# A change to a kernel

A Trainium2 kernel in raw Bass. Each change is traced through the code before it is run; then its result is given, and at the end why.

## The inputs

From the reference program:

~~~python
kernel_name = 'mk_sandwich_d1_jaxref_r8_2a0493'
~~~

The reference program's inputs, by name, type and shape:

~~~text
L0_attn_x: float32 [4, 512, 256]
L0_attn_Wq: float32 [2048, 256]
L0_attn_Wkv: float32 [256, 256]
L0_attn_Wkvh: float32 [32, 256]
L0_attn_Wg: float32 [32, 256]
L0_attn_Wout: float32 [256, 2048]
L0_ffn_router: float32 [256, 8]
L0_ffn_w_up_gate: float32 [8, 256, 352]
L0_ffn_w_down: float32 [8, 176, 256]
L0_ffn_shared_w_up_gate: float32 [256, 1408]
L0_ffn_shared_w_down: float32 [704, 256]
~~~

## The kernel

This version passes the check below. Parts that the changes do not touch are left out, as marked.

~~~python
from contextlib import ExitStack
import numpy as np
import concourse.bass as bass
from concourse import mybir
F32 = mybir.dt.float32
F32R = mybir.dt.float32r
BF16 = mybir.dt.bfloat16
U32 = mybir.dt.uint32
ALU = mybir.AluOpType
ACT = mybir.ActivationFunctionType
AX = mybir.AxisListType
P = 128
EPS = 1e-5
# ... lines 14 to 23 left out
def decoder_layer(nc, x, wq, w0, wout, cos_t, sin_t, ident, causal, before, iota8,
                  router, w_up, w_dn, sw_up, sw_dn, out, dims):
    B, SEQ, H, D, E, NE, NS, CAP, HID, SHID = dims
    T = B * SEQ
    TILES = T // P
    TPB = SEQ // P
    EO = E // P
# ... lines 31 to 33 left out
    SCALE = float(1.0 / np.sqrt(D))
    WCH = 4
# ... lines 36 to 56 left out
    kvh_dram = nc.dram_tensor("kvh_rows", [B * 2 * H, SEQ], F32).ap()
# ... lines 58 to 60 left out
    x_v = x.rearrange("(b t p) e -> b p t e", p=P, t=TPB)
    out_v = out.rearrange("(b t p) e -> b p t e", p=P, t=TPB)
    with ExitStack() as ctx:
        def sem(name):
            return ctx.enter_context(nc.semaphore(name))
        ps = [ctx.enter_context(nc.psum_tensor(f"ps{i}", [P, 512], F32)) for i in range(8)]
# ... lines 67 to 71 left out
        KB = 1024
        SLAB = 207 * KB
        ctx.enter_context(nc.sbuf_tensor("slab", [P, SLAB // 4], F32))
        def place(name, at, shape, dt=F32):
            return nc.alloc_sbuf_tensor_at(name, [P] + list(shape), dt, offset=slab0 + at)
        X_AT, XT_HI, XT_LO, Y_AT = 0, 16 * KB, 32 * KB, 48 * KB
        R1 = 64 * KB
        R2 = R1 + 40 * KB
        PT_AT = R2 + 72 * KB
        ROPE = PT_AT + 10 * KB
        SW0 = ROPE + 4 * KB
        small_at = [SW0 + EO * 2 * PART[0] * 4]
        def small(name, shape, dt=F32):
            size = int(np.prod(shape)) * (2 if dt == BF16 else 4)
            at = small_at[0]
            small_at[0] += -(-size // 32) * 32
            assert small_at[0] <= SLAB
            return place(name, at, shape, dt)
        x_sb = place("x_sb", X_AT, [TILES, E])
        xt_hi = place("xt_hi", XT_HI, [EO, T], F32R)
        xt_lo = place("xt_lo", XT_LO, [EO, T], F32R)
        y_back = place("y_back", XT_HI, [EO, T])
        y_sb = place("y_sb", Y_AT, [TILES, E])
        q_sw = place("q_sw", Y_AT, [SEQ])
        q_cos = place("q_cos", Y_AT + 2 * KB, [SEQ])
# ... lines 97 to 102 stand in the diff
        kt = place("kt", R1 + 32 * KB, [T])
        wo_hi = place("wo_hi", R2, [H, E], F32R)
        wo_lo = place("wo_lo", R2 + 16 * KB, [H, E], F32R)
        wo_raw = place("wo_raw", R2 + 16 * KB, [H, E])
        vp = place("vp", R2 + 32 * KB, [TILES, D])
        q_lo = place("q_lo", R2 + 40 * KB, [2, SEQ], F32R)
        k_lo = place("k_lo", R2 + 44 * KB, [2, SEQ], F32R)
        prob = place("prob", R2 + 48 * KB, [2, PACKED])
        inv_row = place("inv_row", R2 + 58 * KB, [2, SEQ])
        o_t = place("o_t", R2 + 62 * KB, [SEQ])
        o_hi = place("o_hi", R2 + 64 * KB, [2, SEQ], F32R)
        o_lo = place("o_lo", R2 + 68 * KB, [2, SEQ], F32R)
# ... lines 115 to 128 stand in the diff
        after = [R1 + 20 * KB]
# ... lines 130 to 176 left out
        id_f = small("id_f", [P])
        causal_row = small("causal_row", [SEQ])
        zeros = small("zeros", [E])
        vcol = small("vcol", [TPB, B * H])
        stats = small("stats", [TILES, 6])
        mv = small("mv", [TILES, 2])
# ... lines 183 to 188 stand in the diff
        rt_hi, rt_lo = (small(n, [EO, 32], F32R) for n in ("rt_hi", "rt_lo"))
        before_b, ones_b = (small(n, [P], BF16) for n in ("before_b", "ones_b"))
        iota_sb = small("iota_sb", [NE])
# ... lines 192 to 195 left out
        gap, egap, den = (small(n, [TILES]) for n in ("gap", "egap", "den"))
        cw, pos, keep = (small(n, [2, TILES]) for n in ("cw", "pos", "keep"))
        at_in, at_out = (small(n, [2, TILES], U32) for n in ("at_in", "at_out"))
# ... lines 199 to 210 stand in the diff
        gate_psum, gate_copied, v_psum = sem("gate_psum"), sem("gate_copied"), sem("v_psum")
        v_ready = sem("v_ready")
        f_ready, hc_ready, vcol_psum, vcol_ready = sem("f_ready"), sem("hc_ready"), sem("vcol_psum"), sem("vcol_ready")
        wq_hi_ready, wq_ready, wo_hi_ready, wo_ready = (
            sem("wq_hi_ready"), sem("wq_ready"), sem("wo_hi_ready"), sem("wo_ready"))
        q_psum, q_swapped, q_cos_ready, q_sin_ready, q_sum_ready, q_hi_ready, q_ready = (
            sem("q_psum"), sem("q_swapped"), sem("q_cos_ready"), sem("q_sin_ready"), sem("q_sum_ready"),
            sem("q_hi_ready"), sem("q_ready"))
        kh_scaled, kh_hi_ready, kh_ready = sem("kh_scaled"), sem("kh_hi_ready"), sem("kh_ready")
# ... lines 220 to 251 left out
        def tok(b):
            return slice(b * SEQ, (b + 1) * SEQ)
        def head(i):
            return i % H
        def batch(i):
            return i // H
# ... lines 258 to 261 left out
        def wq_part(h):
            return h // WCH if h < WQ_FIRST else h - WQ_FIRST + 2
        def wq_head(i):
            return i + WQ_FIRST if i + WQ_FIRST < H else None
# ... lines 266 to 272 left out
        def xg_src(bank):
            return ps[2][:, 0:EO * P].rearrange("p (o n) -> p o n", o=EO) if bank == 2 else ps[bank][:]
# ... lines 275 to 284 stand in the diff
        LOGIT_BANKS = [(4, 5, 3), (6,)]
# ... lines 286 to 295 left out
        def three_pass(pe, psum, w_hi, w_lo, m_hi, m_lo):
            for o in range(EO):
                for j, (w, m) in enumerate(((w_hi, m_hi), (w_hi, m_lo), (w_lo, m_hi))):
                    last = pe.matmul(psum, w(o), m(o), start=(o == 0 and j == 0),
                                     stop=(o == EO - 1 and j == 2))
            return last
# ... lines 302 to 310 stand in the diff
            sp.dma_start(iota_sb[:], iota8).then_inc(consts_in, 16)
            sp.dma_start(rt_raw[:], router).then_inc(consts_in, 16)
            sp.dma_start(before_f[:], before).then_inc(consts_in, 16)
            for c in range(1, WC):
                sp.dma_start(wq_raw[:, c * WCH:(c + 1) * WCH, :].rearrange("p h (o d) -> p h o d", o=EO),
                             wq[c * WCH:(c + 1) * WCH].rearrange("h p o d -> p h o d")).then_inc(wq_in[c], 16)
                if c == 1:
                    for d in range(WC):
# ... lines 319 to 325 stand in the diff
                    sp.wait_ge(kh_ready, i - 1)
                row = batch(i) * 2 * H + head(i)
                sp.dma_start(kh_row[:, i % 2, :], kvh_dram[row:row + 1, :].to_broadcast([P, SEQ])) \
                    .then_inc(kh_row_in[i % 2], 16)
# ... lines 330 to 340 left out
            def load_shared(part):
                for n, a, at, p_, a2, at2, w in RUNS:
                    if p_ == part:
                        wide, wide2 = min(P, SHID - a * P), SHW[part][a2]
                        src = sw_up[n][:, :, 2 * P * a:2 * P * a + 2 * wide].rearrange("p o (k w) -> p o k w", k=2)
# ... lines 346 to 358 stand in the diff
                    if i == 4:
                        sp.wait_ge(zeros_made, 1)
# ... lines 361 to 401 left out
            for t0, t1 in LAST_LN:
                b = t0 // TPB
                if b < B - 1:
                    sp.wait_ge(out_ready["pool"], t1)
                else:
                    sp.wait_ge(out_ready["dve"], t1 - (B - 1) * TPB)
                sp.dma_start(out_v[b, :, t0 - b * TPB:t1 - b * TPB, :], y_sb[:, t0:t1, :]).then_inc(stored, 16)
# ... lines 409 to 440 stand in the diff
                         wq_raw[:, h0:h1, :].rearrange("p h n -> p (h n)")).then_inc(wq_hi_ready, 1)
# ... lines 442 to 473 stand in the diff
                for k in groups:
                    tiles = S_BANKS[k]
# ... lines 476 to 484 left out
            def first_turned(i):
# ... lines 486 to 488 left out
                col = batch(i) * H + head(i)
# ... lines 490 to 501 stand in the diff
            def head_of_output(i):
# ... lines 503 to 505 left out
                act.copy(o_hi[:, i % 2, :], o_t[:]).then_inc(o_hi_ready, 1)
# ... lines 507 to 522 left out
            def logits_copied(g):
                act.wait_ge(logit_psum, g + 1)
# ... lines 525 to 544 stand in the diff
            for i in range(UNITS):
                if i + 3 < UNITS:
                    swap_q(i + 3)
# ... lines 548 to 553 stand in the diff
                    turned_head(0)
# ... lines 555 to 620 left out
            for n, (t0, t1) in enumerate(LAST_LN):
# ... lines 622 to 626 left out
                for t in range(t0, t1):
                    act.activation(y_sb[:, t, :], y_sb[:, t, :], ACT.Identity, scale=rstd[:, t:t + 1],
                                   bias=out_shift[:, t:t + 1]).then_inc(out_normed, 1)
        @block.tensor
        def _(pe):
# ... lines 632 to 642 stand in the diff
                return three_pass(pe, psum, lambda o: w0_hi[:, o, cols], lambda o: w0_lo[:, o, cols],
                                  lambda o: xt_hi[:, o, tok(b)], lambda o: xt_lo[:, o, tok(b)])
            def gates(b):
# ... lines 646 to 680 stand in the diff
                    pe.wait_ge(q_cos_ready, i)
# ... lines 682 to 688 left out
            def scores(i, groups=range(3)):
# ... lines 690 to 692 left out
                for k in groups:
                    tiles = S_BANKS[k]
                    if i:
                        pe.wait_ge(exp_ready, 3 * (i - 1) + (k + 1))
                    for nt in tiles:
# ... lines 698 to 706 stand in the diff
                for k in groups:
                    if k == 0 and i:
# ... lines 709 to 714 stand in the diff
                        bank, at = pt_slot(mt)
                        for nt in range(mt, NT):
                            src = ROW_AT[nt] + mt * P
# ... lines 718 to 773 left out
            def positions(g):
                pe.wait_ge(chosen_ready, g + 1)
                ts = group_tiles(g)
                dst = ps[TOKEN_BANK[g]][:, POS_AT:POS_AT + (ts.stop - ts.start) * NE]
# ... lines 778 to 797 stand in the diff
                if i + 2 < UNITS:
# ... lines 799 to 801 left out
                    scores(i + 2, [2])
# ... lines 803 to 808 stand in the diff
                    queries(i + 4)
# ... lines 810 to 923 left out
        def _(dve):
            count = [0]
            def done(ins):
                count[0] += 1
                ins.then_inc(dve_c, 1)
                dve.wait_ge(dve_c, count[0])
# ... lines 930 to 933 left out
            for m in (same_expert, same_expert2):
# ... lines 935 to 1003 stand in the diff
            def maxima(i, groups=range(3)):
# ... lines 1005 to 1012 left out
            def rest_turned(i):
# ... lines 1014 to 1016 left out
                for k in (1, 2):
                    dve.wait_ge(pt_psum, 3 * i + (k + 1))
                    for mt in PT_BANKS[k]:
                        bank, at = pt_slot(mt)
                        w = SEQ - mt * P
                        ins = dve.tensor_scalar(pt[:, i % 2, COL_AT[mt]:COL_AT[mt] + w], ps_pt[bank][:, at:at + w],
# ... lines 1023 to 1029 stand in the diff
                dve.wait_ge(o_psum, i + 1)
                dve.wait_ge(inv_row_in[i % 2], 16 * (i // 2 + 1))
# ... lines 1032 to 1034 left out
            def inverses(i):
                dve.wait_ge(exp_ready, 3 * i + 3)
                if i >= 2:
                    dve.wait_ge(inv_stored[i % 2], 16 * (i // 2))
# ... lines 1039 to 1048 stand in the diff
                    .then_inc(wo_ready, 1)
            def take_back(b):
                dve.wait_ge(proj_psum, H * (b + 1))
# ... lines 1052 to 1082 left out
            def rest_of_turned(b):
                for o in range(EO):
                    dve.wait_ge(xt2_hi, b * EO + o + 1)
                    dve.tensor_tensor(xt_lo[:, o, tok(b)], ps[turn_bank(b, o)][:], xt_hi[:, o, tok(b)].bitcast(F32),
                                      ALU.subtract).then_inc(xt2_lo, 1)
            def split_shared(n):
                sw_hi, sw_lo = sw_hl[n]
                dve.wait_ge(sw_in, 16 * EO * RUNS_IN[n])
# ... lines 1091 to 1106 stand in the diff
            for i in range(UNITS):
                if i + 1 < UNITS:
                    inverses(i + 1)
                for b in range(B - 1):
# ... lines 1111 to 1118 left out
                        normalize_y(b, n - 3)
                    if n == 8:
# ... lines 1121 to 1128 stand in the diff
                    cos_q(i + 3)
                rest_turned(i)
# ... lines 1131 to 1141 left out
            def choose(g):
# ... lines 1143 to 1153 left out
                ins = dve.tensor_tensor(gap[:, ts], top[:, ts, 1], top[:, ts, 0], ALU.subtract)
# ... lines 1155 to 1158 left out
                for k in range(2):
                    ins = dve.tensor_tensor(oh[:, k, ts, :], iota_sb[:].unsqueeze(1).to_broadcast([P, nt, NE]),
# ... lines 1161 to 1166 left out
                if g:
                    done(ins)
                    last = group_w[g - 1] - 1
                    ins = dve.tensor_tensor(counts[g][:], counts[g][:],
                                            counts[g - 1][:, :, last:last + 1].to_broadcast([P, NE, nt]), ALU.add)
                ins.then_inc(chosen_ready, 1)
            def find_slots(g):
# ... lines 1174 to 1179 left out
                for k in range(2):
                    ins = dve.tensor_tensor(pos_oh[:, k, ts, :], oh[:, k, ts, :], pos_sb[:, ts, :], ALU.mult)
# ... lines 1182 to 1309 left out
            for t in range((B - 1) * TPB, TILES):
                dve.wait_ge(out_normed, t + 1)
                dve.tensor_tensor(y_sb[:, t, :], x_sb[:, t, :], y_sb[:, t, :], ALU.add).then_inc(out_ready["dve"], 1)
# ... lines 1313 to 1321 stand in the diff
                hs = slice(h0, h1)
                pool.tensor_tensor(wq_lo[:, hs, :, :].rearrange("p h o d -> p (h o d)"),
# ... lines 1324 to 1359 stand in the diff
                    .then_inc(o_lo_ready, 1)
            def add_y(b, half):
                pool.wait_ge(y_n_ready, TPB * b + 2 * half + 2)
                t0 = b * TPB + 2 * half
                xs = x_sb[:, t0:t0 + 2, :].rearrange("p t e -> p (t e)")
                pool.tensor_tensor(xs, xs, y_back[:, half, tok(b)], ALU.add).then_inc(x2_ready, 1)
            def inverse_std2(b, k):
# ... lines 1367 to 1386 stand in the diff
                if i + 3 < UNITS:
                    scale_keys(i + 3)
                    sin_q(i + 3)
                    rotate(i + 3)
                for b in range(B - 1):
# ... lines 1392 to 1394 left out
                    if n == 5 or n == 7:
# ... lines 1396 to 1401 stand in the diff
            pool.wait_ge(slots_cleared, 8 * 16)
# ... lines 1403 to 1444 left out
def kernel(**inputs):
# ... lines 1446 to 1449 left out
    x, wq, wkv, wkvh, wg, wout, router, w_ug, w_dn, sw_ug, sw_dn = (_np.asarray(inputs[n]) for n in (
        "L0_attn_x", "L0_attn_Wq", "L0_attn_Wkv", "L0_attn_Wkvh", "L0_attn_Wg", "L0_attn_Wout", "L0_ffn_router",
        "L0_ffn_w_up_gate", "L0_ffn_w_down", "L0_ffn_shared_w_up_gate", "L0_ffn_shared_w_down"))
    B, SEQ, E = x.shape
    D = wkv.shape[0] // 2
    H = wq.shape[0] // D
    NE, HID = w_dn.shape[:2]
    J = sw_dn.shape[0]
    NS = 2
    EO = E // 128
    CAP = int(_np.ceil(B * SEQ * 2 / NE * 1.25))
# ... lines 1461 to 1469 left out
    tiles = [(i, min(128, SHID - i)) for i in range(0, SHID, 128)]
# ... lines 1471 to 1477 left out
    w0 = _np.concatenate([wkv.T, wkvh.T, wg.T, pad], axis=1)
# ... lines 1479 to 1507 left out
~~~

## The check

Each version is built for the chip and then run in the instruction-level simulator with its race detector on. The run must end, and the outputs must be finite and agree with the reference within bounds. A version can fail by a data race, a semaphore race, a deadlock, NaN or inf, wrong values, a read of memory that it has not written, or a refusal by the build. The simulator fills memory that was never written with NaN and refuses most reads of bytes that still belong to an earlier tile. The race detector takes semaphore waits and drains, with what follows from them, as order. Queue order serves between TensorE's matmuls and transposes, except in the row-tile case below; on another engine it does not order a compute instruction's write after an earlier compute instruction's read, whatever the distance. It also counts as data races, when nothing orders them, two engines on one PSUM bank and 32-partition quadrant, reads included; two matmuls from different row tiles of one tiling mode into one bank and quadrant; and two Pool instructions in which different Q7 cores both read or both write the same 16 partitions, the cores being counted from each operand's start partition. A wait on an engine's compute instruction covers its earlier compute instructions. Most reads of SBUF or PSUM bytes last written under another tensor's name are refused, padding included.

## Change 1, to the kernel above

~~~diff
--- before.py
+++ after.py
@@ -97,6 +97,9 @@
         kh_row = place("kh_row", Y_AT + 4 * KB, [2, SEQ])
         q_hi = place("q_hi", Y_AT + 8 * KB, [2, SEQ], F32R)
         k_hi = place("k_hi", Y_AT + 12 * KB, [2, SEQ], F32R)
+        PLAIN = 2
+        q_rot = place("q_rot", Y_AT + 8 * KB, [PLAIN, SEQ])
+        kh = place("kh", Y_AT + 12 * KB, [PLAIN, SEQ])
         wq_hi = place("wq_hi", R1, [H, EO, D], F32R)
         wq_lo = place("wq_lo", R1 + 16 * KB, [H, EO, D], F32R)
         wq_raw = place("wq_raw", R1 + 16 * KB, [H, EO * D])
@@ -115,14 +118,17 @@
         pt = place("pt", PT_AT, [2, PACKED])
         rope_sb = place("rope_sb", ROPE, [2 * SEQ])
         cos_sb, sin_sb = rope_sb[:, 0:SEQ], rope_sb[:, SEQ:2 * SEQ]
-        xn = place("xn", R2 + 48 * KB, [2, TPB, E])
-        f_t, kvh_t, fcum_t, hc_t, ones_t = (
-            place(n, R2 + 56 * KB + k * 2 * KB, [SEQ])[:, :] for k, n in enumerate(("f_t", "kvh_t", "fcum_t", "hc_t", "ones_t")))
+        xn = place("xn", R1 + 8 * KB, [2, TPB, E])
+        w0_hi = place("w0_hi", R2 + 2 * KB, [EO, 3 * P], F32R)
+        w0_lo = place("w0_lo", R2 + 5 * KB, [EO, 3 * P], F32R)
+        f_t, fcum_t, kvh_t, hc_t = (
+            place(n, R2 + 8 * KB + k * 2 * KB, [SEQ])[:, :] for k, n in enumerate(("f_t", "fcum_t", "kvh_t", "hc_t")))
+        ones_t = place("ones_t", SW0, [SEQ])[:, :]
+        k_sw = place("k_sw", R2 + 42 * KB, [SEQ])
+        k_cos = place("k_cos", R2 + 46 * KB, [SEQ])
         causal_f = place("causal_f", R2 + 66 * KB, [P])
         before_f = place("before_f", R2 + 66 * KB + 512, [P])
         w0_raw = place("w0_raw", R2 + 67 * KB, [EO, 3 * P])
-        w0_hi = place("w0_hi", PT_AT, [EO, 3 * P], F32R)
-        w0_lo = place("w0_lo", PT_AT + 5 * KB, [EO, 3 * P], F32R)
         xn2 = place("xn2", R1, [TILES, E])
         GR = 20
         got = place("got", R1, [GR, E])
@@ -183,6 +189,7 @@
         eps_sb = small("eps_sb", [1])
         std, rstd, shift, var_eps = (small(n, [TILES]) for n in ("std", "rstd", "shift", "var_eps"))
         neg_half = small("neg_half", [TPB])
+        neg_mean = small("neg_mean", [TILES])
         neg_max, row_sum = (small(n, [2, NT]) for n in ("neg_max", "row_sum"))
         row_inv, inv_t = (small(n, [2, NT, SQ]) for n in ("row_inv", "inv_t"))
         rt_raw = small("rt_raw", [EO, 32])
@@ -199,12 +206,14 @@
         id_in, rope_in, consts_in, w0_in = sem("id_in"), sem("rope_in"), sem("consts_in"), sem("w0_in")
         wq_in, wo_in = ([sem(f"{n}{c}") for c in range(WC)] for n in ("wq_in", "wo_in"))
         x_in = [sem(f"x_in{b}") for b in range(B)]
+        x_in_rest = sem("x_in_rest")
         kh_row_in = [sem(f"kh_row_in{r}") for r in range(2)]
         kvh_stored = sem("kvh_stored")
         dve_c = sem("dve_c")
         w0_hi_ready, w0_split, rt_hi_ready, consts_made = (
             sem("w0_hi_ready"), sem("w0_split"), sem("rt_hi_ready"), sem("consts_made"))
         var_ready, std_ready, xn_ready = sem("var_ready"), sem("std_ready"), sem("xn_ready")
+        rstd_ready, xshift_ready = sem("rstd_ready"), sem("xshift_ready")
         xt_psum, xt_hi_ready, xt_lo_ready = sem("xt_psum"), sem("xt_hi_ready"), sem("xt_lo_ready")
         k_psum, k_swapped, k_cos_ready, k_sin_ready, kt_ready = (
             sem("k_psum"), sem("k_swapped"), sem("k_cos_ready"), sem("k_sin_ready"), sem("kt_ready"))
@@ -275,10 +284,9 @@
         def xg_dst(buf, o):
             return buf[:, :, XG_W:CAP] if o is None else buf[:, o, 0:XG_W]
         YO_BANKS = [(0, 2), (2, 2), (4, 1)]
-        def first_turn_bank(b, o):
-            return ((4, 5), (6, 1))[b % 2][o]
-        def gate_bank(b):
-            return 2 + b % 2
+        TURN_BANKS = [(4, 5), (6, 3), (7, 4), (4, 5)]
+        GATE_BANK, KEY_BANK, VALUE_BANK = [2, 4, 5, 6], [1, 5, 6, 7], [7, 6, 7, 4]
+        FACTOR_STEP = 5
         def turn_bank(b, o):
             return (1 if b < B - 1 else 0) + o
         GROUPS = [tuple(range(B - 1)), (B - 1,)]
@@ -302,9 +310,9 @@
         block = ctx.enter_context(nc.Block())
         @block.sync
         def _(sp):
-            sp.dma_start(x_sb[:, 0:TPB, :], x_v[0]).then_inc(x_in[0], 16)
+            sp.dma_start(x_sb[:, 0:2, :], x_v[0, :, 0:2, :]).then_inc(x_in[0], 16)
+            sp.dma_start(w0_raw[:], w0).then_inc(w0_in, 16)
             sp.dma_start(id_f[:], ident).then_inc(id_in, 16)
-            sp.dma_start(w0_raw[:], w0).then_inc(w0_in, 16)
             for b in range(1, B):
                 sp.dma_start(x_sb[:, b * TPB:(b + 1) * TPB, :], x_v[b]).then_inc(x_in[b], 16)
             sp.dma_start(causal_f[:], causal).then_inc(consts_in, 16)
@@ -319,7 +327,7 @@
                         sp.dma_start(wo_raw[:, d * WCH:(d + 1) * WCH, :],
                                      wout[d * WCH:(d + 1) * WCH].rearrange("h d e -> d h e")).then_inc(wo_in[d], 16)
             sp.wait_ge(hc_ready, 1)
-            sp.dma_start(kvh_dram, hc_t).then_inc(kvh_stored, 16)
+            sp.dma_start(kvh_dram[0:2 * H, :], hc_t[0:2 * H, :]).then_inc(kvh_stored, 16)
             sp.wait_ge(kvh_stored, 16)
             def load_kh_row(i):
                 if i >= 2:
@@ -346,13 +354,18 @@
                         dst = sw_raw[part][:, :, 2 * P * a2:2 * P * a2 + 2 * wide2].rearrange("p o (k w) -> p o k w", k=2)
                         for o in range(EO):
                             sp.dma_start(dst[:, o, :, at2:at2 + w], src[:, o, :, at:at + w]).then_inc(sw_in, 16)
-            load_shared(0)
             for i in range(2, 5):
                 load_kh_row(i)
                 if i == 3:
                     spread_inverse(0)
             spread_inverse(1)
             for i in range(UNITS):
+                if i == FACTOR_STEP - 1:
+                    sp.wait_ge(hc_ready, 2)
+                    sp.dma_start(kvh_dram[2 * H:, :], hc_t[2 * H:, :]).then_inc(kvh_stored, 16)
+                if i == FACTOR_STEP:
+                    sp.wait_ge(kvh_stored, 32)
+                    load_shared(0)
                 if i + 5 < UNITS:
                     load_kh_row(i + 5)
                 if 4 <= i < 12:
@@ -409,32 +422,41 @@
             sp.wait_ge(stored, 16 * len(LAST_LN))
         @block.scalar
         def _(act):
+            act.dma_start(x_sb[:, 2:TPB, :], x_v[0, :, 2:TPB, :]).then_inc(x_in_rest, 16)
+            act.dma_start(wq_raw[:, 0:WCH, :].rearrange("p h (o d) -> p h o d", o=EO),
+                          wq[0:WCH].rearrange("h p o d -> p h o d")).then_inc(wq_in[0], 16)
             act.dma_start(cos_sb, cos_t).then_inc(rope_in, 16)
             act.dma_start(sin_sb, sin_t).then_inc(rope_in, 16)
-            act.dma_start(wq_raw[:, 0:WCH, :].rearrange("p h (o d) -> p h o d", o=EO),
-                          wq[0:WCH].rearrange("h p o d -> p h o d")).then_inc(wq_in[0], 16)
-            def std_of(b):
-                act.wait_ge(var_ready, (b + 1) * TPB)
-                act.activation(std[:, b * TPB:(b + 1) * TPB], mv[:, b * TPB:(b + 1) * TPB, 1], ACT.Sqrt,
-                               bias=eps_sb[:, 0:1]).then_inc(std_ready, 1)
+            def std_of_first():
+                act.wait_ge(var_ready, 1)
+                act.activation(std[:, 0:TPB], mv[:, 0:TPB, 1], ACT.Sqrt, bias=eps_sb[:, 0:1]).then_inc(std_ready, 1)
+            def normalize_x(b):
+                act.wait_ge(xshift_ready, b)
+                if b >= 2:
+                    act.wait_ge(xt_psum, (b - 1) * EO)
+                for t in range(TPB):
+                    g = b * TPB + t
+                    act.activation(xn[:, b % 2, t, :], x_sb[:, g, :], ACT.Identity, scale=rstd[:, g:g + 1],
+                                   bias=shift[:, g:g + 1]).then_inc(xn_ready, 1)
             def head_of(b):
                 for o in range(EO):
                     act.wait_ge(xt_psum, b * EO + o + 1)
-                    act.copy(xt_hi[:, o, tok(b)], ps[first_turn_bank(b, o)][:]).then_inc(xt_hi_ready, 1)
+                    act.copy(xt_hi[:, o, tok(b)], ps[TURN_BANKS[b][o]][:]).then_inc(xt_hi_ready, 1)
             def gates_of(b):
                 act.wait_ge(gate_psum, b + 1)
-                rows, src = slice(2 * H * b, 2 * H * (b + 1)), ps[gate_bank(b)]
-                act.copy(kvh_t[rows, :], src[0:2 * H, :])
-                act.copy(f_t[rows, :], src[2 * H:4 * H, :]).then_inc(gate_copied, 1)
+                rows, src = slice(2 * H * b, 2 * H * (b + 1)), ps[GATE_BANK[b]]
+                if b:
+                    act.copy(kvh_t[rows, :], src[0:2 * H, :])
+                act.activation(f_t[rows, :], src[2 * H:4 * H, :], ACT.Exp, scale=-1.0).then_inc(gate_copied, 1)
             def swapped_keys(b):
                 act.wait_ge(k_psum, b + 1)
                 if b:
                     act.wait_ge(kt_ready, b)
-                act.mul(q_sw[0:64, :], ps[0][64:128, :], -SCALE)
-                act.mul(q_sw[64:128, :], ps[0][0:64, :], -SCALE).then_inc(k_swapped, 1)
+                act.mul(k_sw[0:64, :], ps[KEY_BANK[b]][64:128, :], -SCALE)
+                act.mul(k_sw[64:128, :], ps[KEY_BANK[b]][0:64, :], -SCALE).then_inc(k_swapped, 1)
             def values_of(b):
                 act.wait_ge(v_psum, b + 1)
-                act.copy(vp[:, b * TPB:(b + 1) * TPB, :], ps[7][:]).then_inc(v_ready, 1)
+                act.copy(vp[:, b * TPB:(b + 1) * TPB, :], ps[VALUE_BANK[b]][:]).then_inc(v_ready, 1)
             def head_of_wq(h0, h1):
                 act.wait_ge(wq_in[h0 // WCH], 16)
                 act.copy(wq_hi[:, h0:h1, :, :].rearrange("p h o d -> p (h o d)"),
@@ -442,32 +464,10 @@
             def head_of_wo(h):
                 act.wait_ge(wo_in[h // WCH], 16)
                 act.copy(wo_hi[:, h, :], wo_raw[:, h, :]).then_inc(wo_hi_ready, 1)
-            std_of(0)
-            head_of(0)
-            std_of(1)
-            gates_of(0)
-            head_of(1)
-            std_of(2)
-            swapped_keys(0)
-            head_of(2)
-            values_of(0)
-            std_of(3)
-            gates_of(1)
-            swapped_keys(1)
-            head_of(3)
-            gates_of(2)
-            values_of(1)
-            head_of_wq(0, WCH)
-            gates_of(3)
-            swapped_keys(2)
-            act.wait_ge(gate_copied, B)
-            act.activation(f_t, f_t, ACT.Sigmoid).then_inc(f_ready, 1)
-            values_of(2)
-            swapped_keys(3)
-            head_of_wq(WCH, 2 * WCH)
             def swap_q(i):
                 act.wait_ge(q_psum, i + 1)
-                act.wait_ge(q_ready, i) if i else act.wait_ge(kt_ready, B)
+                if i:
+                    act.wait_ge(q_ready, i)
                 act.copy(q_sw[0:64, :], ps_qo[64:128, :])
                 act.copy(q_sw[64:128, :], ps_qo[0:64, :]).then_inc(q_swapped, 1)
             def exps(i, groups=range(3)):
@@ -490,12 +490,12 @@
                 act.activation(pt[:, i % 2, COL_AT[0]:COL_AT[0] + SEQ], ps_pt[0][:], ACT.Copy,
                                scale=vcol[:, 0, col:col + 1]).then_inc(pt_first_ready, 1)
             def head_of_keys(i):
-                act.wait_ge(kh_scaled, i + 1)
+                act.wait_ge(kh_scaled, i + 1 - PLAIN)
                 if i >= 2:
                     act.wait_ge(s_psum, 3 * (i - 1))
                 act.copy(k_hi[:, i % 2, :], kh_row[:, i % 2, :]).then_inc(kh_hi_ready, 1)
             def head_of_queries(i):
-                act.wait_ge(q_sum_ready, i + 1)
+                act.wait_ge(q_sum_ready, i + 1 - PLAIN)
                 if i >= 2:
                     act.wait_ge(s_psum, 3 * (i - 1))
                 act.copy(q_hi[:, i % 2, :], q_sw[:]).then_inc(q_hi_ready, 1)
@@ -525,20 +525,45 @@
                 for n, bank in enumerate(LOGIT_BANKS[g]):
                     ins = act.copy(logit_rows[32 * n:32 * (n + 1), :], ps[bank][0:32, :])
                 ins.then_inc(logit_copied, 1)
+            def factors_as_columns(k):
+                act.wait_ge(vcol_psum, k + 1)
+                if k:
+                    src = ps[5][:].rearrange("p (m b c) -> p m b c", m=TPB, b=B)[:, :, 1:, H:]
+                    act.copy(vcol[:, :, H:].rearrange("p m (b h) -> p m b h", b=B - 1), src).then_inc(vcol_ready, 1)
+                else:
+                    src = ps[3][:, 0:TPB * 2 * H].rearrange("p (m c) -> p m c", m=TPB)[:, :, H:]
+                    act.copy(vcol[:, :, 0:H], src).then_inc(vcol_ready, 1)
+            std_of_first()
+            act.wait_ge(w0_in, 16)
+            act.copy(w0_hi[:], w0_raw[:]).then_inc(w0_hi_ready, 1)
+            head_of_wq(0, WCH)
+            head_of(0)
+            normalize_x(1)
+            gates_of(0)
+            swapped_keys(0)
+            head_of(1)
+            values_of(0)
+            normalize_x(2)
             swap_q(0)
-            act.wait_ge(vcol_psum, 1)
-            act.copy(vcol[:].rearrange("p m (b h) -> p m b h", b=B),
-                     ps[3][:].rearrange("p (m b c) -> p m b c", m=TPB, b=B)[:, :, :, H:]).then_inc(vcol_ready, 1)
-            head_of_keys(0)
-            values_of(3)
-            head_of_queries(0)
+            gates_of(1)
+            swapped_keys(1)
+            values_of(1)
+            head_of(2)
             swap_q(1)
-            head_of_keys(1)
-            head_of_queries(1)
+            factors_as_columns(0)
+            normalize_x(3)
+            head_of_wq(WCH, 2 * WCH)
+            swap_q(2)
+            gates_of(2)
             exps(0)
-            swap_q(2)
+            swapped_keys(2)
+            head_of(3)
+            values_of(2)
             head_of_keys(2)
             head_of_queries(2)
+            gates_of(3)
+            swapped_keys(3)
+            values_of(3)
             exps(1)
             for h in range(WO_FIRST):
                 head_of_wo(h)
@@ -548,6 +573,8 @@
                 first_turned(i)
                 if i + 3 < UNITS:
                     head_of_keys(i + 3)
+                if i == FACTOR_STEP:
+                    factors_as_columns(1)
                 if wq_head(i) is not None:
                     head_of_wq(wq_head(i), wq_head(i) + 1)
                 if i == UNITS - 1:
@@ -632,11 +659,15 @@
             pe.wait_ge(id_in, 16)
             def turn_x(b):
                 pe.wait_ge(xn_ready, (b + 1) * TPB)
-                if b >= 2:
-                    pe.wait_ge(xt_lo_ready, (b - 1) * EO)
+                if b == 2:
+                    pe.wait_ge(v_ready, 1)
+                    pe.wait_ge(gate_copied, 2)
+                if b == 3:
+                    pe.wait_ge(xt_lo_ready, 3 * EO)
+                    pe.wait_ge(gate_copied, 3)
                 for o in range(EO):
                     for t in range(TPB):
-                        ins = pe.transpose(ps[first_turn_bank(b, o)][:, t * P:(t + 1) * P],
+                        ins = pe.transpose(ps[TURN_BANKS[b][o]][:, t * P:(t + 1) * P],
                                            xn[:, b % 2, t, o * P:(o + 1) * P], id_f[:])
                     ins.then_inc(xt_psum, 1)
             def project_rows(psum, cols, b):
@@ -646,35 +677,24 @@
                 pe.wait_ge(w0_split, 1)
                 pe.wait_ge(xt_lo_ready, (b + 1) * EO)
                 if b >= 2:
-                    pe.wait_ge(gate_copied, b - 1)
-                project_rows(ps[gate_bank(b)][:], slice(2 * P, 3 * P), b).then_inc(gate_psum, 1)
+                    pe.wait_ge(k_cos_ready, b)
+                project_rows(ps[GATE_BANK[b]][:], slice(2 * P, 3 * P), b).then_inc(gate_psum, 1)
             def keys(b):
-                if b:
-                    pe.wait_ge(k_cos_ready, b)
-                project_rows(ps[0][:], slice(0, P), b).then_inc(k_psum, 1)
+                if b >= 2:
+                    pe.wait_ge(v_ready, b)
+                project_rows(ps[KEY_BANK[b]][:], slice(0, P), b).then_inc(k_psum, 1)
             def values(b):
-                if b:
-                    pe.wait_ge(v_ready, b)
                 for t in range(TPB):
                     ts = slice(b * SEQ + t * P, b * SEQ + (t + 1) * P)
-                    ins = three_pass(pe, ps[7][:, t * P:(t + 1) * P], lambda o: xt_hi[:, o, ts], lambda o: xt_lo[:, o, ts],
-                                     lambda o: w0_hi[:, o, P:2 * P], lambda o: w0_lo[:, o, P:2 * P])
+                    ins = three_pass(pe, ps[VALUE_BANK[b]][:, t * P:(t + 1) * P], lambda o: xt_hi[:, o, ts],
+                                     lambda o: xt_lo[:, o, ts], lambda o: w0_hi[:, o, P:2 * P], lambda o: w0_lo[:, o, P:2 * P])
                 ins.then_inc(v_psum, 1)
-            turn_x(0)
-            gates(0)
-            turn_x(1)
-            keys(0)
-            values(0)
-            turn_x(2)
-            gates(1)
-            keys(1)
-            turn_x(3)
-            gates(2)
-            values(1)
-            gates(3)
-            keys(2)
-            values(2)
-            keys(3)
+            def turn_factors(k):
+                pe.wait_ge(hc_ready, k + 1)
+                bank, n = (5, 2 * H * B) if k else (3, 2 * H)
+                for mt in range(TPB):
+                    ins = pe.transpose(ps[bank][:, mt * n:(mt + 1) * n], hc_t[0:n, mt * P:(mt + 1) * P], id_f[0:n, 0:n])
+                ins.then_inc(vcol_psum, 1)
             def queries(i):
                 if i:
                     pe.wait_ge(q_swapped, i)
@@ -698,9 +718,11 @@
                         bank, at = s_slot(nt)
                         w = P * (nt + 1)
                         qs = slice(nt * P, (nt + 1) * P)
-                        for j, (q_, k_) in enumerate(((q_hi, k_hi), (q_hi, k_lo), (q_lo, k_hi))):
+                        passes = ((q_rot, kh),) if i < PLAIN else ((q_hi, k_hi), (q_hi, k_lo), (q_lo, k_hi))
+                        for j, (q_, k_) in enumerate(passes):
                             ins = pe.matmul(ps_s[bank][:, at:at + w], q_[:, r, qs], k_[:, r, 0:w],
-                                            start=(nt == tiles[0] and j == 0), stop=(nt == tiles[-1] and j == 2))
+                                            start=(nt == tiles[0] and j == 0),
+                                            stop=(nt == tiles[-1] and j == len(passes) - 1))
                     ins.then_inc(s_psum, 1)
             def turn_probs(i, groups):
                 pe.wait_ge(exp_ready, 3 * i + 3)
@@ -709,6 +731,8 @@
                         pe.wait_ge(pt_rest_ready, 2 * i)
                     if k == 1 and i:
                         pe.wait_ge(pt_rest_ready, 2 * i - 1)
+                    if k == 1 and i == FACTOR_STEP + 1:
+                        pe.wait_ge(vcol_ready, 2)
                     if k == 2:
                         pe.wait_ge(pt_first_ready, i + 1)
                     for mt in PT_BANKS[k]:
@@ -778,20 +802,31 @@
                 pe.matmul(dst, before_b[:], chosen[g][:].rearrange("p e t -> p (e t)"), start=True, stop=False)
                 pe.matmul(dst, ones_b[:], counts[g][:].rearrange("p e t -> p (e t)"), start=False, stop=True) \
                     .then_inc(pos_psum, 1)
-            pe.wait_ge(consts_made, 1)
-            pe.wait_ge(k_cos_ready, B)
+            turn_x(0)
+            gates(0)
+            keys(0)
+            values(0)
+            turn_x(1)
             queries(0)
-            pe.wait_ge(hc_ready, 1)
-            for mt in range(TPB):
-                ins = pe.transpose(ps[3][:, mt * P:(mt + 1) * P], hc_t[:, mt * P:(mt + 1) * P], id_f[:])
-            ins.then_inc(vcol_psum, 1)
-            values(3)
+            gates(1)
+            keys(1)
+            values(1)
             queries(1)
+            turn_x(2)
+            turn_factors(0)
+            pe.wait_ge(k_cos_ready, 1)
             pe.wait_ge(vcol_ready, 1)
             scores(0)
             queries(2)
+            gates(2)
+            keys(2)
+            values(2)
+            turn_x(3)
             scores(1)
+            gates(3)
+            keys(3)
             queries(3)
+            values(3)
             pe.wait_ge(v_ready, B)
             for i in range(UNITS):
                 turn_probs(i, [0, 1])
@@ -803,6 +838,11 @@
                 if i == UNITS - 1:
                     turn(0)
                 weigh_values(i)
+                if i == FACTOR_STEP:
+                    turn_factors(1)
+                if i == 1:
+                    pe.wait_ge(gate_copied, B)
+                    pe.wait_ge(k_cos_ready, B)
                 if i:
                     gather_output(i - 1)
                 if i + 4 < UNITS:
@@ -935,69 +975,58 @@
                 done(dve.memset(m[:], 1.0))
                 dve.memset(m[:, :, 0:1], 0.0)
             done(dve.memset(ones_t, 1.0))
-            def mean_var(b, src, ready):
+            def stats_of_x(b):
+                ts = slice(b * TPB, (b + 1) * TPB)
+                dve.wait_ge(x_in[b], 16)
                 for t in range(b * TPB, (b + 1) * TPB):
-                    ins = dve.bn_stats(stats[:, t, :], src[:, t, :])
+                    if t == 2:
+                        dve.wait_ge(x_in_rest, 16)
+                    ins = dve.bn_stats(stats[:, t, :], x_sb[:, t, :])
                 done(ins)
                 for t in range(b * TPB, (b + 1) * TPB):
-                    dve.bn_aggr(mv[:, t, :], stats[:, t, :]).then_inc(ready, 1)
-            def inverse_std(b, ready, n):
-                dve.wait_ge(ready, n)
-                done(dve.reciprocal(rstd[:, b * TPB:(b + 1) * TPB], std[:, b * TPB:(b + 1) * TPB]))
-            def normalize_x(b):
-                inverse_std(b, std_ready, b + 1)
-                dve.wait_ge(var_ready, (b + 1) * TPB)
+                    ins = dve.bn_aggr(mv[:, t, :], stats[:, t, :])
+                if b:
+                    done(ins)
+                    dve.tensor_scalar(neg_mean[:, ts], mv[:, ts, 0], -1.0, None, ALU.mult)
+                    dve.tensor_scalar(var_eps[:, ts], mv[:, ts, 1], EPS, None, ALU.add).then_inc(var_ready, 1)
+                else:
+                    ins.then_inc(var_ready, 1)
+            def normalize_first():
+                dve.wait_ge(std_ready, 1)
+                done(dve.reciprocal(rstd[:, 0:TPB], std[:, 0:TPB]))
                 for t in range(TPB):
-                    g = b * TPB + t
-                    dve.tensor_scalar(xn[:, b % 2, t, :], x_sb[:, g, :], mv[:, g, 0:1], rstd[:, g:g + 1],
+                    dve.tensor_scalar(xn[:, 0, t, :], x_sb[:, t, :], mv[:, t, 0:1], rstd[:, t:t + 1],
                                       ALU.subtract, ALU.mult).then_inc(xn_ready, 1)
             def rest_of(b):
                 for o in range(EO):
                     dve.wait_ge(xt_hi_ready, b * EO + o + 1)
-                    dve.tensor_tensor(xt_lo[:, o, tok(b)], ps[first_turn_bank(b, o)][:],
+                    dve.tensor_tensor(xt_lo[:, o, tok(b)], ps[TURN_BANKS[b][o]][:],
                                       xt_hi[:, o, tok(b)].bitcast(F32), ALU.subtract).then_inc(xt_lo_ready, 1)
             def cos_of_keys(b):
                 if b:
                     dve.wait_ge(kt_ready, b)
                 dve.wait_ge(k_swapped, b + 1)
-                dve.scalar_tensor_tensor(q_cos[:], ps[0][:], -SCALE, cos_sb, ALU.mult, ALU.mult) \
+                dve.scalar_tensor_tensor(k_cos[:], ps[KEY_BANK[b]][:], -SCALE, cos_sb, ALU.mult, ALU.mult) \
                     .then_inc(k_cos_ready, 1)
-            def roped_keys(b):
-                dve.wait_ge(k_cos_ready, b + 1)
-                dve.wait_ge(k_sin_ready, b + 1)
-                dve.tensor_tensor(kt[:, tok(b)], q_cos[:], q_sw[:], ALU.add).then_inc(kt_ready, 1)
-            def stats_of_x(b):
-                dve.wait_ge(x_in[b], 16)
-                mean_var(b, x_sb, var_ready)
-            def factors():
-                dve.memset(fcum_t[:, 0:1], 1.0)
-                dve.wait_ge(f_ready, 1)
-                done(dve.tensor_tensor_scan(fcum_t[:, 1:SEQ], f_t[:, 0:SEQ - 1], ones_t[:, 0:SEQ - 1], 1.0,
+            def sigmoids(k):
+                n = 2 * H * B if k else 2 * H
+                dve.wait_ge(gate_copied, B if k else 1)
+                done(dve.tensor_scalar(f_t[0:n, :], f_t[0:n, :], 1.0, None, ALU.add))
+                done(dve.reciprocal(f_t[0:n, :], f_t[0:n, :]))
+            def products_of_gates(k):
+                n = 2 * H * B if k else 2 * H
+                dve.memset(fcum_t[0:n, 0:1], 1.0)
+                done(dve.tensor_tensor_scan(fcum_t[0:n, 1:SEQ], f_t[0:n, 0:SEQ - 1], ones_t[0:n, 0:SEQ - 1], 1.0,
                                             ALU.mult, ALU.mult))
-                done(dve.tensor_tensor(kvh_t, kvh_t, fcum_t, ALU.mult))
-                dve.tensor_tensor_scan(hc_t, ones_t, kvh_t, 0.0, ALU.mult, ALU.add).then_inc(hc_ready, 1)
-            stats_of_x(0)
-            normalize_x(0)
-            stats_of_x(1)
-            rest_of(0)
-            normalize_x(1)
-            stats_of_x(2)
-            rest_of(1)
-            normalize_x(2)
-            stats_of_x(3)
-            dve.wait_ge(rope_in, 32)
-            cos_of_keys(0)
-            rest_of(2)
-            roped_keys(0)
-            normalize_x(3)
-            cos_of_keys(1)
-            rest_of(3)
-            roped_keys(1)
-            cos_of_keys(2)
-            roped_keys(2)
-            factors()
-            cos_of_keys(3)
-            roped_keys(3)
+            def scaled_gates(k):
+                n = 2 * H * B if k else 2 * H
+                done(dve.tensor_tensor(kvh_t[0:n, :], kvh_t[0:n, :] if k else ps[GATE_BANK[0]][0:n, :], fcum_t[0:n, :], ALU.mult))
+            def sums_of_gates(k):
+                n = 2 * H * B if k else 2 * H
+                if k:
+                    dve.wait_ge(vcol_ready, 1)
+                    dve.wait_ge(kvh_stored, 16)
+                dve.tensor_tensor_scan(hc_t[0:n, :], ones_t[0:n, :], kvh_t[0:n, :], 0.0, ALU.mult, ALU.add).then_inc(hc_ready, 1)
             def cos_q(i):
                 dve.wait_ge(q_swapped, i + 1)
                 dve.tensor_tensor(q_cos[:], ps_qo[:], cos_sb, ALU.mult).then_inc(q_cos_ready, 1)
@@ -1023,7 +1052,7 @@
                                                 vcol[:, mt, col:col + 1], None, ALU.mult)
                     ins.then_inc(pt_rest_ready, 1)
             def rest_of_keys(i):
-                dve.wait_ge(kh_hi_ready, i + 1)
+                dve.wait_ge(kh_hi_ready, i + 1 - PLAIN)
                 dve.tensor_tensor(k_lo[:, i % 2, :], kh_row[:, i % 2, :], k_hi[:, i % 2, :].bitcast(F32), ALU.subtract) \
                     .then_inc(kh_ready, 1)
             def divide_output(i):
@@ -1039,10 +1068,6 @@
                 done(dve.reciprocal(row_inv[:, i % 2, :, 0], row_sum[:, i % 2, :]))
                 dve.transpose(inv_t[:, i % 2, :, :].rearrange("p t c -> p (t c)"),
                               row_inv[:, i % 2, :, :].rearrange("p t c -> p (t c)")).then_inc(inv_ready, 1)
-            def rest_of_wq(h):
-                dve.wait_ge(wq_hi_ready, wq_part(h) + 1)
-                dve.tensor_tensor(wq_lo[:, h, :, :].rearrange("p o d -> p (o d)"), wq_raw[:, h, :],
-                                  wq_hi[:, h, :, :].bitcast(F32).rearrange("p o d -> p (o d)"), ALU.subtract).then_inc(wq_ready, 1)
             def rest_of_wo(h):
                 dve.wait_ge(wo_hi_ready, h + 1)
                 dve.tensor_tensor(wo_lo[:, h, :], wo_raw[:, h, :], wo_hi[:, h, :].bitcast(F32), ALU.subtract) \
@@ -1091,16 +1116,37 @@
                 dve.tensor_copy(sw_hi, sw_raw[n]).then_inc(sw_split_hi, 1)
                 dve.wait_ge(sw_split_hi, n + 1)
                 dve.tensor_tensor(sw_lo, sw_raw[n], sw_hi.bitcast(F32), ALU.subtract).then_inc(sw_split, 1)
+            def first_scaled_keys():
+                dve.wait_ge(kh_row_in[0], 16)
+                dve.wait_ge(kt_ready, 1)
+                dve.tensor_tensor(kh[:, 0, :], kt[:, tok(0)], kh_row[:, 0, :], ALU.mult).then_inc(kh_ready, 1)
+            stats_of_x(0)
+            normalize_first()
+            stats_of_x(1)
+            rest_of(0)
+            stats_of_x(2)
+            sigmoids(0)
+            products_of_gates(0)
+            dve.wait_ge(rope_in, 32)
+            cos_of_keys(0)
+            scaled_gates(0)
+            sums_of_gates(0)
+            rest_of(1)
+            cos_q(0)
+            stats_of_x(3)
+            cos_of_keys(1)
+            first_scaled_keys()
+            cos_q(1)
+            rest_of(2)
             dve.wait_ge(consts_made, 1)
-            cos_q(0)
-            rest_of_keys(0)
-            cos_q(1)
-            rest_of_keys(1)
             maxima(0)
             cos_q(2)
+            cos_of_keys(2)
+            rest_of(3)
+            inverses(0)
             rest_of_keys(2)
-            inverses(0)
             maxima(1)
+            cos_of_keys(3)
             dve.wait_ge(vcol_ready, 1)
             for h in range(WO_FIRST):
                 rest_of_wo(h)
@@ -1121,8 +1167,14 @@
                         stats_of_x2(b)
                     if n == 11:
                         scale_x2(b)
-                if i and wq_head(i - 1) is not None:
-                    rest_of_wq(wq_head(i - 1))
+                if i == 0:
+                    sigmoids(1)
+                if i == 1:
+                    products_of_gates(1)
+                if i == 2:
+                    scaled_gates(1)
+                if i == 3:
+                    sums_of_gates(1)
                 if i and wo_head(i - 1) is not None:
                     rest_of_wo(wo_head(i - 1))
                 if i + 3 < UNITS:
@@ -1313,9 +1365,8 @@
         @block.gpsimd
         def _(pool):
             pool.memset(zeros[:], 0.0).then_inc(zeros_made, 1)
-            pool.wait_ge(w0_in, 16)
-            pool.tensor_copy(w0_hi[:], w0_raw[:]).then_inc(w0_hi_ready, 1)
             pool.wait_ge(w0_hi_ready, 1)
+            pool.wait_ge(xn_ready, TPB)
             pool.tensor_tensor(w0_lo[:], w0_raw[:], w0_hi[:].bitcast(F32), ALU.subtract).then_inc(w0_split, 1)
             def rest_of_wq(h0, h1):
                 pool.wait_ge(wq_hi_ready, wq_part(h0) + 1)
@@ -1324,36 +1375,47 @@
                                    wq_raw[:, hs, :].rearrange("p h n -> p (h n)"),
                                    wq_hi[:, hs, :, :].bitcast(F32).rearrange("p h o d -> p (h o d)"),
                                    ALU.subtract).then_inc(wq_ready, 1)
-            pool.wait_ge(rope_in, 32)
-            for b in range(B):
+            def inverse_std(b):
+                ts = slice(b * TPB, (b + 1) * TPB)
+                pool.wait_ge(var_ready, b + 1)
+                pool.tensor_tensor(rstd[:, ts], var_eps[:, ts], neg_half[:], ALU.pow).then_inc(rstd_ready, 1)
+                pool.wait_ge(rstd_ready, b)
+                pool.tensor_tensor(shift[:, ts], neg_mean[:, ts], rstd[:, ts], ALU.mult).then_inc(xshift_ready, 1)
+            def constants():
+                pool.wait_ge(consts_in, 4 * 16)
+                pool.tensor_scalar(before_b[:], before_f[:], -1.0, None, ALU.add)
+                pool.tensor_copy(rt_hi[:], rt_raw[:]).then_inc(rt_hi_ready, 1)
+                pool.wait_ge(rt_hi_ready, 1)
+                pool.tensor_tensor(rt_lo[:], rt_raw[:], rt_hi[:].bitcast(F32), ALU.subtract)
+                pool.memset(causal_row[:, 0:SEQ - P], 0.0)
+                pool.tensor_scalar(causal_row[:, SEQ - P:], causal_f[:], -1.0, None, ALU.mult).then_inc(consts_made, 1)
+            def roped_keys(b):
                 pool.wait_ge(k_swapped, b + 1)
-                pool.tensor_tensor(q_sw[:], q_sw[:], sin_sb, ALU.mult).then_inc(k_sin_ready, 1)
-                if b == 0:
-                    pool.wait_ge(consts_in, 4 * 16)
-                    pool.wait_ge(id_in, 16)
-                    pool.tensor_scalar(before_b[:], before_f[:], -1.0, None, ALU.add)
-                    pool.tensor_copy(rt_hi[:], rt_raw[:]).then_inc(rt_hi_ready, 1)
-                    pool.wait_ge(rt_hi_ready, 1)
-                    pool.tensor_tensor(rt_lo[:], rt_raw[:], rt_hi[:].bitcast(F32), ALU.subtract)
-                    pool.memset(causal_row[:, 0:SEQ - P], 0.0)
-                    pool.tensor_scalar(causal_row[:, SEQ - P:], causal_f[:], -1.0, None, ALU.mult).then_inc(consts_made, 1)
-                if b == 2:
-                    rest_of_wq(0, WCH)
+                pool.tensor_tensor(k_sw[:], k_sw[:], sin_sb, ALU.mult).then_inc(k_sin_ready, 1)
+                pool.wait_ge(k_sin_ready, b + 1)
+                pool.wait_ge(k_cos_ready, b + 1)
+                pool.tensor_tensor(kt[:, tok(b)], k_cos[:], k_sw[:], ALU.add).then_inc(kt_ready, 1)
             def sin_q(i):
                 pool.wait_ge(q_swapped, i + 1)
                 pool.tensor_tensor(q_sw[:], q_sw[:], sin_sb, ALU.mult).then_inc(q_sin_ready, 1)
             def rotate(i):
                 pool.wait_ge(q_cos_ready, i + 1)
                 pool.wait_ge(q_sin_ready, i + 1)
-                pool.tensor_tensor(q_sw[:], q_cos[:], q_sw[:], ALU.add).then_inc(q_sum_ready, 1)
+                if i < PLAIN:
+                    pool.tensor_tensor(q_rot[:, i, :], q_cos[:], q_sw[:], ALU.add).then_inc(q_ready, 1)
+                else:
+                    pool.tensor_tensor(q_sw[:], q_cos[:], q_sw[:], ALU.add).then_inc(q_sum_ready, 1)
             def rest_of_queries(i):
-                pool.wait_ge(q_hi_ready, i + 1)
+                pool.wait_ge(q_hi_ready, i + 1 - PLAIN)
                 pool.tensor_tensor(q_lo[:, i % 2, :], q_sw[:], q_hi[:, i % 2, :].bitcast(F32), ALU.subtract) \
                     .then_inc(q_ready, 1)
             def scale_keys(i):
                 pool.wait_ge(kh_row_in[i % 2], 16 * (i // 2 + 1))
-                pool.tensor_tensor(kh_row[:, i % 2, :], kt[:, tok(batch(i))], kh_row[:, i % 2, :], ALU.mult) \
-                    .then_inc(kh_scaled, 1)
+                if i < PLAIN:
+                    pool.tensor_tensor(kh[:, i, :], kt[:, tok(0)], kh_row[:, i, :], ALU.mult).then_inc(kh_ready, 1)
+                else:
+                    pool.tensor_tensor(kh_row[:, i % 2, :], kt[:, tok(batch(i))], kh_row[:, i % 2, :], ALU.mult) \
+                        .then_inc(kh_scaled, 1)
             def rest_of_output(i):
                 pool.wait_ge(o_hi_ready, i + 1)
                 pool.tensor_tensor(o_lo[:, i % 2, :], o_t[:], o_hi[:, i % 2, :].bitcast(F32), ALU.subtract) \
@@ -1367,20 +1429,26 @@
                 pool.wait_ge(var2_ready, 2 * b + k + 1)
                 ts = slice(b * TPB, (b + 1) * TPB)
                 pool.tensor_tensor(rstd[:, ts], var_eps[:, ts], neg_half[:], ALU.pow).then_inc(rstd2_ready, 1)
-            pool.wait_ge(kt_ready, B)
+            inverse_std(1)
+            rest_of_wq(0, WCH)
+            inverse_std(2)
+            pool.wait_ge(rope_in, 32)
+            roped_keys(0)
             sin_q(0)
             rotate(0)
-            scale_keys(0)
-            rest_of_queries(0)
+            inverse_std(3)
+            constants()
+            roped_keys(1)
+            scale_keys(1)
             sin_q(1)
             rotate(1)
-            scale_keys(1)
-            rest_of_queries(1)
-            rest_of_wq(WCH, 2 * WCH)
             scale_keys(2)
             sin_q(2)
             rotate(2)
+            rest_of_wq(WCH, 2 * WCH)
+            roped_keys(2)
             rest_of_queries(2)
+            roped_keys(3)
             for i in range(UNITS):
                 if i:
                     rest_of_output(i - 1)
@@ -1396,6 +1464,8 @@
                         add_y(b, n // 7)
                 if i + 3 < UNITS:
                     rest_of_queries(i + 3)
+                if i and wq_head(i - 1) is not None:
+                    rest_of_wq(wq_head(i - 1), wq_head(i - 1) + 1)
             rest_of_output(UNITS - 1)
             inverse_std2(B - 1, 0)
             inverse_std2(B - 1, 1)
~~~

### Trace

1. The hunks in order.
 - Layout: `q_rot` overlays `q_hi`, and `kh` overlays `k_hi`. `xn` goes to R1+8K, `w0_hi`/`w0_lo` to R2+2K/5K, the gate tiles to R2+8K..16K and `ones_t` to SW0. `k_sw` and `k_cos` take R2+42K and R2+46K.
 - New names: `neg_mean`, `x_in_rest`, `rstd_ready`, `xshift_ready`. The bank tables become TURN, GATE, KEY and VALUE.
 - SP: of batch 0's x only tiles 0:2 are loaded here, kvh is stored in two parts, and `load_shared(0)` comes later.
 - ACT: w0 head, normalisation, exp for the gates, `PLAIN` offsets, two column copies, a new order.
 - PE: new banks and waits, one fp32 pass for units 0 and 1, `turn_factors`, a new order.
 - DVE: split gate work, `first_scaled_keys`, a new order.
 - Pool: `inverse_std`, `roped_keys`, `rotate` and `scale_keys` branches, all `rest_of_wq`.

2. Sizes. `three_pass` and `[EO, 3 * P]` with E=256 give EO=2, and SEQ=512 gives 2 KiB per row of gates. The old store of all of `hc_t`, 128 rows, into `kvh_dram`, `[B * 2 * H, SEQ]`, fixes 2·H·B=128, and with B=4 H=16. `w0_hi` is 3 KiB: 2K..5K, and `w0_lo` 5K..8K, just below `f_t` at 8K. `xn` is 8 KiB: R1+8K..16K, over `wq_hi` heads 8 to 15, which ACT writes only in the unit loop.

3. Does the second gate round spoil batch 0? `sigmoids(1)` runs over rows 0:128, so rows 0:32 get 1/(1+s) with s in (0,1), finite. `scaled_gates(1)` multiplies their `kvh_t` again, still finite. The second store takes `hc_t[2 * H:, :]`, and `factors_as_columns(1)` takes batches `1:`. The spoiled rows reach nobody; their transposes are finite.

4. `hc_t` is rewritten in `sums_of_gates(1)`. Earlier readers are `turn_factors(0)` and the first DMA. `dve.wait_ge(vcol_ready, 1)` and `dve.wait_ge(kvh_stored, 16)` close both. `ones_t` is last read there; `load_shared(0)` comes after `kvh_stored` 32, which follows `hc_ready` 2.

5. Bank 2 holds the gates of batch 0. ACT reads rows 32:64 and DVE reads rows 0:32 in `scaled_gates(0)`. The Trainium skill's PSUM page says different quadrants of one bank may be used at once. DVE has also waited on `gate_copied` 1.

6. Vcol for batches 1 to 3. PE at unit 6 has `pe.wait_ge(vcol_ready, 2)` before group 1, so the `pt_psum` counts that DVE and ACT wait on later carry that order. Columns 0:H stay untouched by the second copy. `factors_as_columns(1)` waits on a PE transpose that follows `weigh_values(5)`; `hc_ready` 2 comes from DVE unit 3, so no cycle shows.

7. `k_sw` overlays `q_lo` slot 1, and `k_cos` overlays `k_lo` slot 1. `rest_of_queries(3)` waits for `q_hi_ready` 2, which follows ACT's wait on `q_sum_ready` 2, from Pool's `rotate(3)` after `roped_keys(3)`. `rest_of_keys(3)` likewise rests on `kh_scaled` 2 from `scale_keys(3)`. Both overwrites are ordered.

8. `q_hi` over `q_rot`: `head_of_queries(2)` waits for `s_psum` 3, the end of `scores(0)`, and unit 3 waits for 6. The same holds for `k_hi` over `kh`. Each `q_rot` and `kh` row is written whole under its own name.

9. Semaphores with several producers. `xn_ready`: DVE gives 1..4, ACT gives 5 on. ACT's `normalize_x(1)` waits for `xshift_ready` 1, which needs `var_ready` 2, which DVE signals after `normalize_first`. That one is ordered. `q_ready`: all increments are on Pool. `wq_ready` is now Pool only. `kt_ready`: Pool only.

10. `kh_ready` has two producers. DVE: `dve.tensor_tensor(kh[:, 0, :], ...).then_inc(kh_ready, 1)` for unit 0. Pool: `pool.tensor_tensor(kh[:, i, :], ...).then_inc(kh_ready, 1)` with i=1. DVE then resumes with `rest_of_keys(2)`. Is Pool's increment bound to come after the DVE one?

11. Pool before `scale_keys(1)`: `inverse_std(3)` waits for `var_ready` 4, from `stats_of_x(3)`. `roped_keys(1)` waits for `k_swapped` 2 and `k_cos_ready` 2. On DVE the order is `stats_of_x(3)`, `cos_of_keys(1)`, `first_scaled_keys()`. Each of these waits is met before `first_scaled_keys` starts. The last Pool wait is `kh_row_in[1]` ≥ 16, from `load_kh_row(1)`, which skips the `kh_ready` wait since i < 2. Nothing puts Pool behind `first_scaled_keys`.

12. The reverse direction: `first_scaled_keys` waits for `kh_row_in[0]` and `kt_ready` 1, the latter from `roped_keys(0)`. It does not wait for `scale_keys(1)`. The two increments are unordered, so value 1 may stand for either row of `kh`.

13. Who waits for value 1? SP in `load_kh_row(2)`: `sp.wait_ge(kh_ready, i - 1)` is 1. It then overwrites `kh_row` slot 0, which `first_scaled_keys` reads. Pool's increment alone can open that wait, with the DVE read unfinished. The wait inside `scores(0)` is left out, but the SP one is printed. SP's earlier `hc_ready` 1 comes before `first_scaled_keys` in DVE order, so it does not help.

14. Later values: `rest_of_keys(2)` waits for `kh_hi_ready` 1, which follows `kh_scaled` 1 from `scale_keys(2)`, after `scale_keys(1)` on Pool. Value 3 is therefore unique; only values 1 and 2 are loose.

15. Start-up progress. DVE `cos_q(1)` needs ACT `swap_q(1)`, after `head_of(2)`. PE issues `queries(1)` before `turn_x(2)`, and `turn_x(2)` needs only `v_ready` 1, `gate_copied` 2 and `xn_ready` 12, all reachable. `maxima(0)` needs `scores(0)`, whose inputs are behind nothing later on DVE. No deadlock appears. The place of `wo_hi` heads 8 to 15 over the gate tiles depends on left-out `WO_FIRST` lines.

16. Weighing: arithmetic, overlays and progress hold on the printed lines. The fault is the shared `kh_ready`, where DVE and Pool increments with no order can each meet SP's wait for 1. The resulting overwrite of `kh_row` slot 0 is a possible data race, but it exists only through that ambiguous wait. The forecast is a semaphore race.

Verdict before the run: it fails with a semaphore race (chance of passing: 12 in 100).

### Result

The version failed with a semaphore race.

~~~text
SemaphoreRace: Pool (I-10911) increments semaphore 159:kh_ready from 1 to 2 and is not ordered after SP (I-191)'s wait for it >= 1, which can be met by DVE (I-8396) (incremented it to 1) and also by this update: on hardware the wait may pass after either.
~~~

## Trying a fix

Steps 10 to 13 found this. DVE (I-8396) is `first_scaled_keys`, Pool (I-10911) is `scale_keys(1)`, and SP (I-191) waits for 1 in `load_kh_row(2)`. Pool's `kh_ready` increment must follow DVE's; a wait before it orders both values.

~~~diff
--- before.py
+++ after.py
@@ -1413,4 +1413,5 @@
                 pool.wait_ge(kh_row_in[i % 2], 16 * (i // 2 + 1))
                 if i < PLAIN:
+                    pool.wait_ge(kh_ready, i)
                     pool.tensor_tensor(kh[:, i, :], kt[:, tok(0)], kh_row[:, i, :], ALU.mult).then_inc(kh_ready, 1)
                 else:
~~~

With `i` = 1, Pool waits for `kh_ready` 1, which only DVE can supply, so its own increment always makes 2. SP's wait for 1 gains one meaning, and `rest_of_keys(2)` follows through `kh_scaled`. DVE reaches `first_scaled_keys` without anything from Pool beyond `roped_keys(0)`, so no cycle appears. The remaining risk is a second fault in start-up overlays or in left-out lines, hidden by this one; the printed bank and semaphore orders look sound. Chance of passing: 77 in 100.

The patched version passed the check.

The pass confirms that ordering Pool's increment behind DVE's was what the check lacked, and that the start-up waits still make progress there; the patched version was not run on a chip. The patch cures the fault and leaves row 1 on Pool. It gives up the overlap of Pool's multiply for row 1 of `kh` with DVE's for row 0. The printed code shows no other place that needs the same mend.

## Why change 1 failed

The deciding rule: an increment that a `wait_ge` did not count is safe when it is ordered after the wait, or after the increments that the wait counted. Pool's had neither order; the patch supplies the second. In the starting kernel the printed increments of `kh_ready` all came from DVE's `rest_of_keys`, one engine in issue order.

A chip can be harmed (not run). The Trainium skill's architecture page says engines run in parallel and synchronise only through semaphores. If Pool came first, SP could reload `kh_row` slot 0 for unit 2 before DVE had read unit 0's row.

The trace in hindsight. The forecast was right, and by the real cause. Steps 10 to 13 decided it, and they hold. Step 14's "only values 1 and 2 are loose" needs care: a wait for 2 needs both increments, so only which lands last is open there; the wait for 1 is the one that can pass with a row unfinished. Steps 2, 13 and 15 touch left-out lines (`WQ_FIRST`, the wait in `scores`, `WO_FIRST`), and the finding rests on none of them. The patched version keeps the gate split, the overlays and the bank tables and passes, which settles those doubts for the checker.

To carry over. When a change lets a second engine increment an existing semaphore, take each count that any engine waits for and ask which sets of increments can reach it. With `wait_ge` and increments of 1, as here, an increment that the wait is not meant to count must be ordered after that wait, or after the increments that the wait counts.
